# A change to a kernel

A Trainium2 kernel in Tile. Each change is traced through the code before it is run; then its result is given, and at the end why.

## The inputs

From the reference program:

~~~python
kernel_name = 'mk_gnn_resnorm_d2_gnn_r32_04fd47'
~~~

The reference program's inputs, by name, type and shape:

~~~text
x: float32 [3125, 128]
src: int32 [100000]
dst: int32 [100000]
edge_attr_16: float32 [100000, 16]
edge_type_4: int32 [100000]
L0_gnn_W: float32 [128, 128]
L0_gnn_b: float32 [128]
L1_gnn_rel_emb: float32 [4, 8]
L1_gnn_W_l: float32 [4, 128, 512]
L1_gnn_b_l: float32 [4, 512]
L1_gnn_W_r: float32 [4, 128, 512]
L1_gnn_b_r: float32 [4, 512]
L1_gnn_W_e: float32 [4, 24, 512]
L1_gnn_att: float32 [4, 4, 128]
L1_gnn_bias: float32 [4, 128]
L1_gnn_gate: float32 [4]
L1_gnn_g1: float32 [128]
L1_gnn_bt1: float32 [128]
L1_gnn_g2: float32 [128]
L1_gnn_bt2: float32 [128]
L1_gnn_Wf1: float32 [128, 256]
L1_gnn_bf1: float32 [256]
L1_gnn_Wf2: float32 [256, 128]
L1_gnn_bf2: float32 [128]
~~~

## The kernel

This version passes the check below. Parts that the changes do not touch are left out, as marked.

~~~python
from contextlib import ExitStack
import concourse.bass as bass
import concourse.tile as tile
from concourse import mybir
from concourse.bass import ds
from concourse.masks import make_identity
from concourse._compat import with_exitstack
F32 = mybir.dt.float32
I32 = mybir.dt.int32
U16 = mybir.dt.uint16
BF16 = mybir.dt.bfloat16
AF = mybir.ActivationFunctionType
OP = mybir.AluOpType
AX = mybir.AxisListType
ENG = mybir.EngineType
PSUM = bass.MemoryType.PSUM
DRAM = bass.MemoryType.DRAM
P = 128
N = 3125
E = 100000
F = 128
R = 4
H = 4
HC = H * F
DE = 16
DR = 8
NB = P - DE
NBLK = -(-N // NB)
# ... lines 29 to 33 left out
NT = (E + NK * (P - 1)) // P
NTC = -(-NT // P)
PW = 2 + DE
TW = HC + H
BIG = 1.0e30
EPS = 1.0e-5
SLOPE = 0.2
# ... lines 41 to 43 left out
def general(ctx: ExitStack, tc: tile.TileContext, a, out):
    nc = tc.nc
    NLAST = N - (NBLK - 1) * NB
    consts = ctx.enter_context(tc.tile_pool(name="consts", bufs=1))
    dram = ctx.enter_context(tc.tile_pool(name="dram", bufs=1, space=DRAM))
    sorted_d = dram.tile([P * NT, PW], F32, name="sorted_d")
    acc0_d = dram.tile([NT + 1, NB, F + 1], F32, name="acc0_d")
    h_d = dram.tile([NBLK * NB, F], F32, name="h_d")
    tab_d = dram.tile([NK, P, TW], F32, name="tab_d")
    acc1_d = dram.tile([NT + 1, NB, TW], F32, name="acc1_d")
    def bcast(src, n, parts):
        return bass.AP(tensor=src.tensor, offset=src.offset, ap=[[0, parts], [1, n]])
    ident = consts.tile([P, P], F32, name="ident")
# ... lines 57 to 60 left out
    ones = consts.tile([P, P], F32, name="ones")
# ... lines 62 to 69 left out
    with tc.tile_pool(name="srt", bufs=1) as srt, tc.tile_pool(name="srt2", bufs=3) as srt2, \
            tc.tile_pool(name="srtp", bufs=1, space=PSUM) as srtp:
# ... lines 72 to 100 left out
        nc.vector.scalar_tensor_tensor(key_b, blk, float(R), typ_i, op0=OP.mult, op1=OP.add)
# ... lines 102 to 168 left out
        for keep, of in ((keep0, blk_i), (keep1, key_f)):
# ... lines 170 to 196 left out
    edges = ctx.enter_context(tc.tile_pool(name="edges", bufs=1))
    sp = edges.tile([P, NT, PW], F32, name="sp")
    nc.sync.dma_start(sp, sorted_d.rearrange("(p t) w -> p t w", p=P))
    def src_of(t):
        return bass.IndirectOffsetOnAxis(ap=sp[:, t, 0:1].bitcast(I32), axis=0)
    h_all = edges.tile([NB, NBLK, F], F32, name="h_all")
    with tc.tile_pool(name="l0c", bufs=1) as l0c, tc.tile_pool(name="l0", bufs=4) as l0, \
            tc.tile_pool(name="l0p", bufs=4, space=PSUM) as l0p:
# ... lines 205 to 210 left out
        z0 = l0c.tile([NB, TW], F32, name="z0")
# ... lines 212 to 214 left out
        accp = l0.tile([NB, F + 1], F32, name="acc0")
# ... lines 216 to 223 left out
            ps = l0p.tile([NB, F + 1], F32, name="ps0")
            nc.tensor.matmul(ps, s, g, start=True, stop=True)
            acc = l0.tile([NB, F + 1], F32, name="acc0")
# ... lines 227 to 237 left out
        st = pool.tile([NB, 6], F32, name="bst", bufs=3)
        nc.vector.bn_stats(st, x)
        nc.vector.bn_aggr(mv, st)
    with tc.tile_pool(name="m0c", bufs=1) as m0c, tc.tile_pool(name="m0", bufs=3) as m0, \
            tc.tile_pool(name="m0p", bufs=2, space=PSUM) as m0p:
        w0 = m0c.tile([F, F], F32, name="w0")
        nc.sync.dma_start(w0, a["L0_gnn_W"])
        b0 = m0c.tile([NB, F], F32, name="b0")
        nc.sync.dma_start(b0, bcast(a["L0_gnn_b"], F, NB))
        r_all = m0c.tile([NB, NBLK, F], F32, name="r_all")
        mv = m0c.tile([NB, NBLK, 2], F32, name="mv0")
        for b in range(NBLK):
            n = NB if b < NBLK - 1 else NLAST
            xb = m0.tile([NB, F], F32, name="xb")
# ... lines 252 to 261 left out
            mean = m0.tile([NB, F], F32, name="mean")
# ... lines 263 to 282 left out
    l1c = ctx.enter_context(tc.tile_pool(name="l1c", bufs=1))
    wl = l1c.tile([F, R, TW], F32, name="wl")
    att = l1c.tile([P, R, HC], F32, name="att")
# ... lines 286 to 289 left out
    with tc.tile_pool(name="tbc", bufs=1) as tbc, tc.tile_pool(name="tb", bufs=2) as tb, \
            tc.tile_pool(name="tbp", bufs=2, space=PSUM) as tbp:
        wr = tbc.tile([F, R, TW], F32, name="wr")
        nc.scalar.dma_start(wr[:, :, :HC], a["L1_gnn_W_r"].rearrange("r f h -> f r h"))
        we = tbc.tile([DE, R, TW], F32, name="we")
        nc.scalar.dma_start(we[:, :, :HC], a["L1_gnn_W_e"][:, 0:DE, :].rearrange("r d h -> d r h"))
        cw = tbc.tile([DR + 2, R, HC], F32, name="cw")
# ... lines 297 to 299 left out
        cr = tbc.tile([DR + 2, R], F32, name="cr")
# ... lines 301 to 303 left out
        cb = tbc.tile([NB, R, TW], F32, name="cb")
        for r in range(R):
            cp = tbp.tile([NB, HC], F32, name="xp")
# ... lines 307 to 309 left out
        def with_att(w, n):
            for r in range(R):
                tmp = tb.tile([P, HC], F32, name="tmp")
# ... lines 313 to 322 left out
        for b in range(NBLK):
            htp = tbp.tile([F, NB], F32, name="htp")
            nc.tensor.transpose(htp, h_all[:, b], ident[:NB, :NB])
            ht = tb.tile([F, NB], F32, name="ht")
            nc.scalar.activation(ht, htp, AF.Copy)
            row = tb.tile([NB, R, TW], F32, name="row")
            xa = tbp.tile([NB, R, H], F32, name="xa")
            for r in range(R):
                xp = tbp.tile([NB, HC], F32, name="xp")
# ... lines 332 to 336 left out
    with tc.tile_pool(name="at", bufs=3) as at, tc.tile_pool(name="atp", bufs=1, space=PSUM) as atp:
# ... lines 338 to 340 left out
        mp = at.tile([NB, H], F32, name="m", bufs=6)
        nc.vector.memset(mp, -BIG)
        chain = {"acc": accp, "m": mp}
        def stage_a(t):
            d = T[t] = {}
            d["hs"] = at.tile([P, F], F32, name="hs", bufs=9)
            nc.gpsimd.indirect_dma_start(
                out=d["hs"], out_offset=None, in_=h_d,
                in_offset=src_of(t))
# ... lines 350 to 384 left out
        def stage_d(t):
# ... lines 386 to 389 left out
            tm = at.tile([NB, H], F32, name="tm")
# ... lines 391 to 394 left out
            me = at.tile([NB, H], F32, name="meff")
# ... lines 396 to 438 left out
    with tc.tile_pool(name="fc", bufs=1) as fc, tc.tile_pool(name="fw", bufs=1) as fw, \
            tc.tile_pool(name="fp", bufs=2, space=PSUM) as fp:
# ... lines 441 to 472 left out
        for b in range(NBLK):
# ... lines 474 to 507 left out
            tmp = fw.tile([NB, F], F32, name="tmp")
# ... lines 509 to 513 left out
        for b in range(NBLK):
# ... lines 515 to 518 left out
            tp = fp.tile([F, NB], F32, name="hm")
# ... lines 520 to 556 left out
WW = 16
UQ, UP = 80, 152
WA = 32
WQ = 64
TT = 784
TR = 112
TC = TT // TR
GT = 8
NGR = TT // GT
NQ = TT // 4
NP = 3200
NB2 = NP // P
NPW = NP + WQ
XW = HC + H
RW = 4 * P + 2
LO = -1.0e28
class Ordered:
    def __init__(self, tc, engine):
        self.tc, self.engine, self.last = tc, engine, None
    def __getattr__(self, name):
        f = getattr(self.engine, name)
        def issue(*args, **kw):
            ins = f(*args, **kw)
            if self.last is not None:
                self.tc.add_manual_dep(ins.ins, self.last,
                                       mybir.DependencyInfo(mybir.DependencyClass.NoSync, mybir.DependencyReason.DATA),
                                       reason="order of issue")
            self.last = ins.ins.name
# ... lines 585 to 591 stand in the diff
@with_exitstack
def gnn_kernel(ctx: ExitStack, tc: tile.TileContext, a, out):
    nc = tc.nc
    fp_ = ctx.enter_context(tc.tile_pool(name="flag", bufs=1))
    flag = fp_.tile([1, 1], I32, name="flag")
    windows(tc, a, out, flag)
    v = nc.values_load(flag[0:1, 0:1], min_val=0, max_val=1,
                       skip_runtime_bounds_check_because="a comparison's result")
    with tc.If(v > 0):
        general(tc, a, out)
@with_exitstack
def windows(ctx: ExitStack, tc: tile.TileContext, a, out, flag):
    nc = tc.nc
    cst = ctx.enter_context(tc.tile_pool(name="cst", bufs=1))
    dram = ctx.enter_context(tc.tile_pool(name="fdram", bufs=1, space=DRAM))
    S = {}
    seg_d = S["seg_d"] = dram.tile([TT, P], BF16, name="seg_d")
    rm_d = S["rm_d"] = dram.tile([TT, RW], BF16, name="rm_d")
    fl_d = dram.tile([3, TT], F32, name="fl_d")
    eam_d = dram.tile([NQ, P, 512], F32, name="eam_d")
    xl_d = dram.tile([NP * R, XW], F32, name="xl_d")
    xr_d = dram.tile([NP * R * 2, HC], F32, name="xr_d")
    h_d = dram.tile([NB2, P, F], F32, name="fh_d")
    ident = cst.tile([P, P], F32, name="f_ident")
    loc_e = cst.tile([P, TT], BF16, name="loc_e")
    xli_e = S["xli_e"] = cst.tile([P, TT], I32, name="xli_e")
    typ_e = cst.tile([P, TT], BF16, name="typ_e")
    d0_i = S["d0_i"] = cst.tile([1, TT], I32, name="d0_i")
# ... lines 620 to 622 left out
    iw = cst.tile([P, P], F32, name="iw")
    pid = cst.tile([P, 1], I32, name="pid")
    ir = cst.tile([P, R], F32, name="ir")
    attw = cst.tile([P, H, 2, WA], F32, name="attw")
    vw = cst.tile([P, 2, WA], F32, name="vw")
    tng = cst.tile([P, TT, R], BF16, name="tng")
    rv = cst.tile([P, NQ], F32, name="rv")
    weh = cst.tile([P, HC], F32R, name="weh")
    wel = cst.tile([P, HC], F32R, name="wel")
    make_identity(nc, ident)
    nc.gpsimd.iota(iw, pattern=[[1, P]], base=0, channel_multiplier=0, allow_small_or_imprecise_dtypes=True)
    nc.gpsimd.iota(pid, pattern=[[0, 1]], base=0, channel_multiplier=1)
    nc.gpsimd.iota(ir, pattern=[[1, R]], base=0, channel_multiplier=0, allow_small_or_imprecise_dtypes=True)
    def bcast(src, n, parts):
        return bass.AP(tensor=src.tensor, offset=src.offset, ap=[[0, parts], [1, n]])
    def of_tile(t, col):
        return bass.IndirectOffsetOnAxis(ap=col[:, t:t + 1], axis=0)
    xr_n = xr_d.rearrange("(n k) c -> n k c", k=2 * R)
    def node(t, eng):
        return nc.values_load(d0_i[0:1, t:t + 1], engines=[eng], min_val=0, max_val=N - 1,
                              skip_runtime_bounds_check_because="a node's number")
    def onehot8(pool, g, w, ve=nc.vector):
        o = pool.tile([P, GT, w], F32, name="oh")
        ve.tensor_tensor(o, loc_e[:, g * GT:(g + 1) * GT].unsqueeze(2).to_broadcast([P, GT, w]),
                         iw[:, :w].unsqueeze(1).to_broadcast([P, GT, w]), op=OP.is_equal)
        return o
    def ints(pool, name, op, v, op2=None, v2=None):
        t = pool.tile([P, 1], I32, name=name)
        nc.vector.tensor_scalar(t, pid, v, v2, op0=op, op1=op2) if op2 else \
            nc.vector.tensor_scalar(t, pid, v, None, op0=op)
        f = pool.tile([P, 1], F32, name=name + "f")
        nc.vector.tensor_copy(f, t)
        return f
# ... lines 656 to 665 stand in the diff
            def rows(name, key, pad, eng):
                t = pr.tile([TR, TC, P], I32, name=name)
                nc.vector.memset(t[:, TC - 1], pad)
                v = a[key]
                eng.dma_start(t[:, :TC - 1], v[0:n0].rearrange("(c p e) -> p c e", p=TR, e=P))
                eng.dma_start(t[:full, TC - 1], v[n0:n0 + full * P].rearrange("(p e) -> p e", e=P))
                eng.dma_start(t[full:full + 1, TC - 1, :E - n0 - full * P],
                              v[n0 + full * P:E].rearrange("(o e) -> o e", o=1))
                return t
            def floats(name, t):
                f = pr.tile([TR, TC, P], F32, name=name)
                nc.vector.tensor_copy(f, t)
                return f
            def to_e(dst_t, f):
                for c0, c1 in ((0, 4), (4, TC)):
                    tp = prp.tile([P, 4, TR], F32, name="tp")
                    for c in range(c0, c1):
                        nc.tensor.transpose(tp[:, c - c0], f[:, c], ident[:TR, :TR])
                    nc.vector.tensor_copy(dst_t[:, c0 * TR:c1 * TR].rearrange("p (c t) -> p c t", t=TR),
                                          tp[:, :c1 - c0])
# ... lines 686 to 695 stand in the diff
            ones = pr.tile([P, 1], F32, name="ones")
            nc.vector.memset(ones, 1.0)
# ... lines 698 to 704 stand in the diff
            for i, e in enumerate((0, P - 1)):
                fp_ = prp.tile([TC, TR], F32, name="fp_")
                nc.tensor.transpose(fp_, dst[:, :, e], ident[:TR, :TR])
                nc.vector.tensor_copy(fl[:, i], fp_)
            ti = pr.tile([TC, TR], F32, name="ti")
            nc.gpsimd.iota(ti, pattern=[[1, TR]], base=0, channel_multiplier=TR,
                           allow_small_or_imprecise_dtypes=True)
            w0 = fl[:, 2]
            nc.vector.tensor_copy(w0, fl[:, 0])
            kd = pr.tile([TC, 2, TR], F32, name="kd")
            for k, t1 in ((2, 4 * UP), (4, 4 * UQ)):
                v0 = w0.rearrange("c (a k) -> c a k", k=k)
                df, mk = (kd[:, i].rearrange("c (a k) -> c a k", k=k) for i in range(2))
                nc.vector.tensor_scalar(kd[:, 1], ti, float(t1), None, op0=OP.is_lt)
                nc.vector.tensor_tensor(df, v0[:, :, 0:1].to_broadcast([TC, TR // k, k]), v0, op=OP.subtract)
                nc.vector.tensor_mul(df, df, mk)
                nc.vector.tensor_add(w0, w0, kd[:, 0])
            nc.sync.dma_start(fl_d.rearrange("i (c p) -> c i p", p=TR), fl)
            rfl = pr.tile([16, 3, TT], F32, name="rfl")
            nc.sync.dma_start(rfl.rearrange("p i t -> p (i t)"),
                              bass.AP(tensor=fl_d.tensor, offset=fl_d.offset, ap=[[0, 16], [1, 3 * TT]]))
            rF, rL, rB = (rfl[:, i] for i in range(3))
            wt = prp.tile([TR, TC], F32, name="fp_")
            nc.tensor.transpose(wt, w0, ident[:TC, :TC])
            loc = pr.tile([TR, TC, P], F32, name="loc")
            nc.vector.tensor_tensor(loc, dst, wt.unsqueeze(2).to_broadcast([TR, TC, P]), op=OP.subtract)
            to_e(loc_e, loc)
            lastt = E // P
# ... lines 733 to 739 left out
            tm = l0c.tile([P, TT, R], BF16, name="tmr")
            nc.vector.tensor_tensor(tm, typ_e.unsqueeze(2).to_broadcast([P, TT, R]),
                                    ir.unsqueeze(1).to_broadcast([P, TT, R]), op=OP.is_equal)
            seg = pr.tile([TR, TC, P], BF16, name="seg")
            nc.vector.scalar_tensor_tensor(seg, loc, float(R), typ, op0=OP.mult, op1=OP.add)
            nc.sync.dma_start(seg_d.rearrange("(c p) e -> p c e", p=TR), seg)
            rm = pr.tile([TR, TC, RW], BF16, name="rm")
            b, k, f, l = (rm[:, :, o:o + P] for o in (0, P + 2, 2 * P + 2, 3 * P + 2))
            nc.vector.memset(k[:, :, 0:1], 0.0)
            nc.vector.tensor_tensor(k[:, :, 1:], dst[:, :, 1:], dst[:, :, :P - 1], op=OP.is_equal)
            nc.vector.tensor_scalar(b, k, 1.0, BIG, op0=OP.subtract, op1=OP.mult)
            nc.vector.memset(rm[:, :, P:P + 2], -BIG)
            nsr = pr.tile([TR, TC], F32, name="nsr")
            nc.vector.tensor_tensor(nsr, dst[:, :, 0], dst[:, :, P - 1], op=OP.not_equal)
            nc.vector.tensor_tensor(src, dst, dst[:, :, 0:1].to_broadcast([TR, TC, P]), op=OP.is_equal)
            nc.vector.tensor_tensor(f, src, nsr.unsqueeze(2).to_broadcast([TR, TC, P]), op=OP.mult)
            nc.vector.tensor_tensor(l, dst, dst[:, :, P - 1:].to_broadcast([TR, TC, P]), op=OP.is_equal)
            nc.sync.dma_start(rm_d.rearrange("(c p) x -> p c x", p=TR), rm)
            nc.vector.tensor_tensor(src[:, :, 1:], dst[:, :, 1:], dst[:, :, :P - 1], op=OP.is_lt)
            nc.vector.tensor_reduce(bad[:TR, 0:1], src[:, :, 1:], AX.XY, OP.add)
            sj = pr.tile([1, TT], F32, name="sj")
            def count(j, n):
                nc.vector.tensor_reduce(bad[0:1, j:j + 1], sj[:, :n], AX.X, OP.add)
            rF4, rL4 = (x[0:1].rearrange("p (u i) -> p u i", i=4) for x in (rF, rL))
            for j, (w, x, y) in enumerate((
                    (W, rF[0:1], rL[0:1]), (WQ - WW + 1, rF4[:, :, 0], rF4[:, :, 3]),
                    (WW, rF4[:, :UQ, 0], rL4[:, :UQ, 3]), (WW, rF[0:1, 4 * UQ:4 * UP:2], rL[0:1, 4 * UQ + 1:4 * UP:2]))):
                n = x.shape[1]
                nc.vector.scalar_tensor_tensor(sj[:, :n], x, float(w - 1), y, op0=OP.add, op1=OP.is_lt)
                count(1 + j, n)
            nc.vector.tensor_tensor(sj[:, :TT - 1], rF[0:1, 1:], rL[0:1, :TT - 1], op=OP.is_lt)
# ... lines 771 to 778 stand in the diff
            nc.vector.tensor_reduce(bs, bp, AX.X, OP.add)
            nc.vector.tensor_scalar(flag, bs, 0.0, None, op0=OP.is_gt)
            lk = pr.tile([16, TT, 2], F32, name="lk")
            nc.vector.memset(lk[:, 0, 0:1], 0.0)
            nc.vector.tensor_tensor(lk[:, 1:, 0], rF[:, 1:], rL[:, :TT - 1], op=OP.is_equal)
            nc.vector.tensor_tensor(lk[:, :, 1], rF, rL, op=OP.is_equal)
            lkf = lk.rearrange("p t i -> p (t i)")
            nc.vector.tensor_scalar(tb[:, :2 * TT], lkf, 1.0, BIG, op0=OP.subtract, op1=OP.mult)
            nc.vector.memset(tb[:, 2 * TT:], -BIG)
            nc.vector.tensor_copy(tk, lkf)
            nsv = ns2.rearrange("p (t i) -> p t i", i=2)
            nc.vector.memset(nsv[:, :, 1], 1.0)
# ... lines 791 to 1008 stand in the diff
            tc.tile_pool(name="atp", bufs=1, space=PSUM) as atp:
        p64, p16 = ints(ac, "p64", OP.logical_shift_right, 1), ints(ac, "p16", OP.bitwise_and, 15)
        p4, pi = ints(ac, "p4", OP.bitwise_and, 3), ints(ac, "pi", OP.logical_shift_right, 5)
        pu = ints(ac, "pu", OP.logical_shift_right, 2, OP.bitwise_and, 4)
        ph = ints(ac, "ph", OP.logical_shift_right, 2, OP.bitwise_and, 3)
        pq = ac.tile([P, 1], F32, name="pq")
        nc.vector.tensor_add(pq, pi, pu)
        pqh = ac.tile([P, 1], F32, name="pqh")
        nc.vector.scalar_tensor_tensor(pqh, pq, float(H), ph, op0=OP.mult, op1=OP.add)
        def sel(name, n, f):
            t = ac.tile([P, n], F32, name=name)
            nc.vector.tensor_scalar(t, iw[:, :n], f, None, op0=OP.is_equal)
            return t
        hrsel, qm, rsum, rsel = sel("hrsel", 16, p16), sel("qm", GT, pq), sel("rsum", 32, pqh), sel("rsel", R, p4)
        tps = atp.tile([16, P], F32, name="row", bufs=2)
        nc.tensor.transpose(tps, hrsel, ident)
# ... lines 1025 to 1027 left out
        nc.scalar.dma_start(gw, bcast(a["L1_gnn_gate"], R, P))
        gs = ac.tile([P, 2], F32, name="gs")
        nc.vector.tensor_reduce(gs[:, 0:1], gw, AX.X, OP.max)
        nc.vector.tensor_scalar(gw, gw, gs[:, 0:1], None, op0=OP.subtract)
        nc.scalar.activation(gw, gw, AF.Exp)
        nc.vector.tensor_reduce(gs[:, 1:2], gw, AX.X, OP.add)
        nc.vector.reciprocal(gs[:, 1:2], gs[:, 1:2])
# ... lines 1035 to 1040 left out
        RG, EG = 3, 2 * GT
# ... lines 1042 to 1049 left out
        Q, G = {}, {}
        pe, ve, act, pool, sp = (Ordered(tc, e) for e in (nc.tensor, nc.vector, nc.scalar, nc.gpsimd, nc.sync))
# ... lines 1052 to 1054 left out
        def load_rows(u):
# ... lines 1056 to 1058 left out
            d["sg"] = at.tile([P, 512], BF16, name="sg", bufs=3)
            sv = S["seg_d"][u * 4:u * 4 + 4, :]
            sp.dma_start(d["sg"], bass.AP(tensor=sv.tensor, offset=sv.offset, ap=[[0, P], [1, 512]]))
            if u % 2 == 0:
                g = G[u // 2] = {}
                g["rm"] = at.tile([P, RW], BF16, name="rm", bufs=5)
                rv_ = S["rm_d"][u * 4:u * 4 + 8, :]
# ... lines 1066 to 1076 left out
        def load(u):
            d = Q[u]
            d["xl"] = at.tile([P, 4, XW], F32, name="xl", bufs=10)
            for i in range(4):
                pool.indirect_dma_start(out=d["xl"][:, i], out_offset=None, in_=xl_d,
                                        in_offset=of_tile(u * 4 + i, S["xli_e"]))
        def onehots(u):
            d = Q[u]
            d["oh"] = at.tile([P, 512], F32R, name="oht", bufs=2)
            ve.tensor_scalar(d["oh"], d["sg"], p64, None, op0=OP.is_equal)
# ... lines 1087 to 1160 left out
        def ends_p(g):
            d = G[g]
            d["xp"] = atp.tile([16, GT, 4], F32, name="sm_p")
            pe.matmul(d["xp"], hrsel, d["x"], start=True, stop=True)
        def ends(g):
            xp = G[g]["xp"]
# ... lines 1167 to 1172 left out
        def joint(g):
            c0, n = g * 2 * GT, min(WJ, 2 * TT - g * 2 * GT)
            k0 = g % RG * EG
# ... lines 1176 to 1230 left out
        def joined4(g):
            d = G[g]
            wp = d["wp"]
            oh = onehot8(at, g, WA, ve)
# ... lines 1235 to 1245 left out
        def spread(u):
            d = Q[u]
            d["ohq"] = at.tile([P, P], F32, name="ohq")
            ve.tensor_scalar(d["ohq"], iw, rv[:, u:u + 1], None, op0=OP.is_equal)
# ... lines 1250 to 1253 left out
        def add_sums_p(u):
            d = Q[u]
            d["fo"] = atp.tile([P, P], F32, name="fo")
            pe.matmul(d["fo"], d["ags"], d["ohq"], start=True, stop=True)
        def add_sums(u):
            fo = Q.pop(u)["fo"]
# ... lines 1260 to 1306 left out
    with tc.tile_pool(name="fc", bufs=1) as fc, tc.tile_pool(name="fw", bufs=3) as fw, \
            tc.tile_pool(name="fp", bufs=2, space=PSUM) as fp:
# ... lines 1309 to 1336 left out
        def stats(mv, x):
            st = fw.tile([P, 6], F32, name="fst")
            nc.vector.bn_stats(st, x)
            nc.vector.bn_aggr(mv, st)
# ... lines 1341 to 1351 left out
            tmp = fw.tile([P, F], F32, name="tmp")
# ... lines 1353 to 1417 left out
~~~

## The check

Each version is built for the chip and then run in the instruction-level simulator with its race detector on. The run must end, and the outputs must be finite and agree with the reference within bounds. A version can fail by a data race, a semaphore race, a deadlock, NaN or inf, wrong values, a read of memory that it has not written, or a refusal by the build. The simulator fills memory that was never written with NaN and refuses most reads of bytes that still belong to an earlier tile. Tile gives a tile its slot at its first write; tiles of one tag take their slots in the order in which the code first writes them, while other ready work may be reordered; a deadlock over slots is found when the kernel is built.

## Change 1, to the kernel above

~~~diff
--- before.py
+++ after.py
@@ -585,7 +585,7 @@
             return ins
         return issue
 def behind(b):
-    return min(NGR, -(-int(TT * (P * (b + 1) / N) ** 0.5 + 6) // GT))
+    return min(NQ, -(-int(TT * (P * (b + 1) / N) ** 0.5 + 6) // 4))
 def windows_of(u):
     k = 4 if u < UQ else 2 if u < UP else 1
     return [(i, k) for i in range(0, 4, k)]
@@ -656,10 +656,12 @@
     with tc.tile_pool(name="l0c", bufs=1) as l0c:
         acc0 = l0c.tile([P, 2, NPW], F32, name="acc0")
         src_e = l0c.tile([P, TT], I32, name="src_e")
-        xgs = {}
+        XG = 24
+        xg = l0c.tile([P, XG, F + 1], F32, name="xg")
+        nc.vector.memset(xg[:, :, F:], 1.0)
+        pool = Ordered(tc, nc.gpsimd)
         def gather(t):
-            xgs[t] = l0c.tile([P, F], F32, name="xg", bufs=24)
-            nc.gpsimd.indirect_dma_start(out=xgs[t], out_offset=None, in_=a["x"], in_offset=of_tile(t, src_e))
+            pool.indirect_dma_start(out=xg[:, t % XG, :F], out_offset=None, in_=a["x"], in_offset=of_tile(t, src_e))
         with tc.tile_pool(name="pr", bufs=1) as pr, tc.tile_pool(name="prp", bufs=2, space=PSUM) as prp:
             n0 = (TC - 1) * TR * P
             full = (E - n0) // P
@@ -686,10 +688,10 @@
             srci = rows("srci", "src", 0, nc.scalar)
             dsti = rows("dsti", "dst", N - 1, nc.sync)
             typi = rows("typi", "edge_type_4", R, nc.scalar)
-            thr = pr.tile([1, NGR], F32, name="thr")
+            thr = pr.tile([1, NQ], F32, name="thr")
             nc.vector.memset(thr, 0.0)
             for b in range(NB2):
-                if behind(b) < NGR:
+                if behind(b) < NQ:
                     nc.vector.memset(thr[:, behind(b):behind(b) + 1], float(P * (b + 1)))
             bad = pr.tile([P, 8], F32, name="bad")
             nc.vector.memset(bad, 0.0)
@@ -698,7 +700,7 @@
             nc.vector.memset(acc0, 0.0)
             src = floats("src", srci)
             to_e(src_e, src)
-            for t in range(16):
+            for t in range(XG):
                 gather(t)
             dst = floats("dst", dsti)
             fl = pr.tile([TC, 3, TR], F32, name="fl")
@@ -771,8 +773,8 @@
             count(5, TT - 1)
             nc.vector.tensor_tensor(sj[:, :NGR - 2], rF[0:1, 2 * GT::GT], rL[0:1, GT - 1:TT - 2 * GT:GT], op=OP.is_le)
             count(6, NGR - 2)
-            nc.vector.tensor_tensor(sj[:, :NGR], rF[0:1, ::GT], thr, op=OP.is_lt)
-            count(7, NGR)
+            nc.vector.tensor_tensor(sj[:, :NQ], rF4[:, :, 0], thr, op=OP.is_lt)
+            count(7, NQ)
             bp = prp.tile([1, 8], F32, name="bp", bufs=1)
             nc.tensor.matmul(bp, ones, bad, start=True, stop=True)
             bs = pr.tile([1, 1], F32, name="bs")
@@ -791,218 +793,272 @@
             nc.vector.tensor_scalar(nsv[:, :, 0], lk[:, :, 1], -1.0, 1.0, op0=OP.mult, op1=OP.add)
         with tc.tile_pool(name="m0c", bufs=1) as m0c, tc.tile_pool(name="l0", bufs=2) as l0, \
                 tc.tile_pool(name="l0e", bufs=1) as l0e, tc.tile_pool(name="m0", bufs=2) as m0, \
-                tc.tile_pool(name="l0p", bufs=2, space=PSUM) as l0p, \
+                tc.tile_pool(name="l0p", bufs=1, space=PSUM) as l0p, \
                 tc.tile_pool(name="m0p", bufs=1, space=PSUM) as m0p:
-            ones = l0e.tile([P, P], F32, name="fones")
-            nc.vector.memset(ones, 1.0)
+            pe, ve, act, sp = (Ordered(tc, e) for e in (nc.tensor, nc.vector, nc.scalar, nc.sync))
+            one = l0e.tile([1, 1], F32, name="one")
+            nc.vector.memset(one, 1.0)
+            jobs = {}
+            def at_step(s, eng, f):
+                jobs.setdefault((s, eng), []).append(f)
             def bank():
                 return l0p.tile([P, 4, P], F32, name="mp")
-            def edge_weights():
-                we = l0e.tile([P, HC], F32, name="fwe")
-                attr = l0e.tile([P, HC], F32, name="attr")
-                for i in range(2):
-                    for r in range(R):
-                        p0 = r * 2 * DE + i * DE
-                        nc.sync.dma_start(we[p0:p0 + DE], a["L1_gnn_W_e"][r, 0:DE, :])
-                        nc.sync.dma_start(attr[p0:p0 + DE], bcast(a["L1_gnn_att"][r], HC, DE))
-                nc.scalar.activation(weh, we, AF.Copy)
-                nc.vector.tensor_sub(wel, we, weh.bitcast(F32))
-                nc.vector.tensor_mul(attr, attr, we)
-                v2 = l0e.tile([P, H], F32, name="v2")
-                nc.vector.tensor_reduce(v2, attr.rearrange("p (h c) -> p h c", h=H), AX.X, OP.add)
-                nc.vector.tensor_scalar(v2, v2, SLOPE, None, op0=OP.mult)
-                arow = l0e.tile([R * H, F], F32, name="arow")
-                nc.sync.dma_start(arow, a["L1_gnn_att"].rearrange("r h c -> (r h) c"))
-                atp_ = bank()[:, 0, :R * H]
-                nc.tensor.transpose(atp_, arow, ident[:R * H, :R * H])
-                nc.vector.memset(attw, 0.0)
-                nc.vector.memset(vw, 0.0)
-                for i in range(2):
-                    nc.vector.tensor_copy(vw[:, i, 16 * i:16 * i + 16].rearrange("p (h r) -> p h r", r=R),
-                                          v2.unsqueeze(2).to_broadcast([P, H, R]))
-                    for h in range(H):
-                        nc.vector.tensor_scalar(attw[:, h, i, 16 * i + 4 * h:16 * i + 4 * h + 4],
-                                                atp_.rearrange("p (r h) -> p h r", r=R)[:, h], 1.0 - SLOPE, None,
-                                                op0=OP.mult)
-            def places():
-                fb = l0e.tile([P, TT], F32, name="fb")
-                nc.sync.dma_start(fb, bcast(fl_d[2:3, :], TT, P))
-                fbv = fb.rearrange("p (u i) -> p u i", i=4)
-                p5, p31 = ints(l0e, "p5", OP.logical_shift_right, 5), ints(l0e, "p31", OP.bitwise_and, 31)
-                i4 = l0e.tile([P, 4], F32, name="i4")
-                nc.vector.tensor_scalar(i4, iw[:, :4], p5, None, op0=OP.is_equal)
-                nc.vector.tensor_scalar(rv, fbv[:, :, 0], -1.0, p31, op0=OP.mult, op1=OP.add)
-                for i in range(4):
-                    nc.vector.scalar_tensor_tensor(rv, fbv[:, :, i], i4[:, i:i + 1], rv, op0=OP.mult, op1=OP.add)
-            def rows_of_sources():
-                nc.vector.tensor_scalar_min(xli_e, typ_e, float(R - 1))
-                nc.vector.scalar_tensor_tensor(xli_e, src_e, R, xli_e, op0=OP.mult, op1=OP.add)
-                nc.vector.tensor_scalar(tng, tm, 1.0, BIG, op0=OP.subtract, op1=OP.mult)
+            we, attr = (m0.tile([P, HC], F32, name="xf") for _ in range(2))
+            arow = l0e.tile([R * H, F], F32, name="arow")
+            fb = l0e.tile([P, TT], F32, name="fb")
             w0 = m0c.tile([F, F], F32, name="w0")
             b0 = m0c.tile([P, F], F32, name="b0")
             wl = m0c.tile([F, R, XW], F32, name="wl")
             wr = m0c.tile([F, R, HC], F32, name="wr")
             cl = m0c.tile([P, R, XW], F32, name="cl")
             cb = m0c.tile([P, R, HC], F32, name="cb")
-            def table_weights():
-                nc.sync.dma_start(w0, a["L0_gnn_W"])
-                nc.sync.dma_start(b0, bcast(a["L0_gnn_b"], F, P))
-                nc.sync.dma_start(wl[:, :, :HC], a["L1_gnn_W_l"].rearrange("r f h -> f r h"))
-                nc.sync.dma_start(wr, a["L1_gnn_W_r"].rearrange("r f h -> f r h"))
-                nc.sync.dma_start(cl[:, :, :HC], bass.AP(tensor=a["L1_gnn_b_l"].tensor, offset=a["L1_gnn_b_l"].offset,
-                                                         ap=[[0, P], [HC, R], [1, HC]]))
-                cr = l0e.tile([DR + 1, R], F32, name="cr")
-                nc.vector.memset(cr, 1.0)
+            cr = l0e.tile([DR + 1, R], F32, name="cr")
+            nc.vector.memset(cr, 1.0)
+            def load_edge_weights():
+                for i in range(2):
+                    for r in range(R):
+                        p0 = r * 2 * DE + i * DE
+                        sp.dma_start(we[p0:p0 + DE], a["L1_gnn_W_e"][r, 0:DE, :])
+                        sp.dma_start(attr[p0:p0 + DE], bcast(a["L1_gnn_att"][r], HC, DE))
+                sp.dma_start(arow, a["L1_gnn_att"].rearrange("r h c -> (r h) c"))
+                sp.dma_start(fb, bcast(fl_d[2:3, :], TT, P))
+            def load_table_weights():
+                sp.dma_start(w0, a["L0_gnn_W"])
+                sp.dma_start(b0, bcast(a["L0_gnn_b"], F, P))
+                sp.dma_start(wl[:, :, :HC], a["L1_gnn_W_l"].rearrange("r f h -> f r h"))
+                sp.dma_start(wr, a["L1_gnn_W_r"].rearrange("r f h -> f r h"))
+                sp.dma_start(cl[:, :, :HC], bass.AP(tensor=a["L1_gnn_b_l"].tensor, offset=a["L1_gnn_b_l"].offset,
+                                                    ap=[[0, P], [HC, R], [1, HC]]))
                 with nc.allow_non_contiguous_dma(reason="32 values"):
-                    nc.sync.dma_start(cr[0:DR, :], a["L1_gnn_rel_emb"].rearrange("r d -> d r"))
-                for r in range(R):
-                    at_ = l0e.tile([P, HC], F32, name="att")
-                    nc.sync.dma_start(at_, bcast(a["L1_gnn_att"][r], HC, P))
-                    nc.vector.tensor_scalar(at_, at_, SLOPE, None, op0=OP.mult)
-                    for w in (wl, cl):
-                        tmp = l0e.tile([P, HC], F32, name="tmp")
-                        nc.vector.tensor_mul(tmp, w[:, r, :HC], at_)
-                        nc.vector.tensor_reduce(w[:, r, HC:XW], tmp.rearrange("p (h c) -> p h c", h=H), AX.X, OP.add)
-                    cw = l0e.tile([DR + 1, HC], F32, name="cw")
-                    nc.sync.dma_start(cw[0:DR], a["L1_gnn_W_e"][r, DE:DE + DR, :])
-                    nc.sync.dma_start(cw[DR:DR + 1], bcast(a["L1_gnn_b_r"][r], HC, 1))
+                    sp.dma_start(cr[0:DR, :], a["L1_gnn_rel_emb"].rearrange("r d -> d r"))
+            def edge_weights():
+                act.activation(weh, we, AF.Copy)
+                ve.tensor_sub(wel, we, weh.bitcast(F32))
+                ve.tensor_mul(attr, attr, we)
+                v2 = l0e.tile([P, H], F32, name="v2")
+                ve.tensor_reduce(v2, attr.rearrange("p (h c) -> p h c", h=H), AX.X, OP.add)
+                ve.tensor_scalar(v2, v2, SLOPE, None, op0=OP.mult)
+                atp_ = bank()[:, 0, :R * H]
+                pe.transpose(atp_, arow, ident[:R * H, :R * H])
+                ve.memset(attw, 0.0)
+                ve.memset(vw, 0.0)
+                for i in range(2):
+                    ve.tensor_copy(vw[:, i, 16 * i:16 * i + 16].rearrange("p (h r) -> p h r", r=R),
+                                   v2.unsqueeze(2).to_broadcast([P, H, R]))
+                    for h in range(H):
+                        ve.tensor_scalar(attw[:, h, i, 16 * i + 4 * h:16 * i + 4 * h + 4],
+                                         atp_.rearrange("p (r h) -> p h r", r=R)[:, h], 1.0 - SLOPE, None, op0=OP.mult)
+            def places():
+                fbv = fb.rearrange("p (u i) -> p u i", i=4)
+                i4 = l0e.tile([P, 4], F32, name="i4")
+                ve.tensor_scalar(i4, iw[:, :4], p5, None, op0=OP.is_equal)
+                ve.tensor_scalar(rv, fbv[:, :, 0], -1.0, p31, op0=OP.mult, op1=OP.add)
+                for i in range(4):
+                    ve.scalar_tensor_tensor(rv, fbv[:, :, i], i4[:, i:i + 1], rv, op0=OP.mult, op1=OP.add)
+            def rows_of_sources():
+                ve.tensor_scalar_min(xli_e, typ_e, float(R - 1))
+                ve.scalar_tensor_tensor(xli_e, src_e, R, xli_e, op0=OP.mult, op1=OP.add)
+                ve.tensor_scalar(tng, tm, 1.0, BIG, op0=OP.subtract, op1=OP.mult)
+            def linear_weights(r, w):
+                def f():
+                    at_ = m0.tile([P, HC], F32, name="xf")
+                    sp.dma_start(at_, bcast(a["L1_gnn_att"][r], HC, P))
+                    tmp = m0.tile([P, HC], F32, name="tmp", bufs=1)
+                    ve.tensor_mul(tmp, w[:, r, :HC], at_)
+                    ve.tensor_reduce(w[:, r, HC:XW], tmp.rearrange("p (h c) -> p h c", h=H), AX.X, OP.add)
+                    ve.tensor_scalar(w[:, r, HC:XW], w[:, r, HC:XW], SLOPE, None, op0=OP.mult)
+                return f
+            def constant(r):
+                def f():
+                    cw = m0.tile([P, HC], F32, name="xf")[:DR + 1]
+                    sp.dma_start(cw[0:DR], a["L1_gnn_W_e"][r, DE:DE + DR, :])
+                    sp.dma_start(cw[DR:DR + 1], bcast(a["L1_gnn_b_r"][r], HC, 1))
                     cp = bank().rearrange("p a b -> p (a b)")
-                    nc.tensor.matmul(cp, cr[:, r:r + 1].to_broadcast([DR + 1, P]), cw, start=True, stop=True)
-                    nc.scalar.activation(cb[:, r], cp, AF.Copy)
-            def chunk(c):
-                rows = l0.tile([TR, P * DE], F32, name="earow", bufs=1)
+                    pe.matmul(cp, cr[:, r:r + 1].to_broadcast([DR + 1, P]), cw, start=True, stop=True)
+                    act.activation(cb[:, r], cp, AF.Copy)
+                return f
+            p5, p31 = ints(l0e, "p5", OP.logical_shift_right, 5), ints(l0e, "p31", OP.bitwise_and, 31)
+            load_edge_weights()
+            load_table_weights()
+            for i, f in enumerate([edge_weights, rows_of_sources] +
+                                  [linear_weights(r, w) for r in range(R) for w in (wl, cl)] +
+                                  [constant(r) for r in range(R)]):
+                at_step(4 + i, "ve", f)
+            ees, erows = {}, {}
+            def load_chunk(c):
+                rows = erows[c] = l0e.tile([TR, P * DE], F32, name="earow")
                 v = a["edge_attr_16"].rearrange("e d -> (e d)")
                 w = P * DE
                 o = c * TR * w
                 full = min(TR, (E * DE - o) // w)
                 if full < TR:
-                    nc.vector.memset(rows, 0.0)
-                nc.sync.dma_start(rows[:full], v[o:o + full * w].rearrange("(p x) -> p x", x=w))
+                    ve.memset(rows, 0.0)
+                sp.dma_start(rows[:full], v[o:o + full * w].rearrange("(p x) -> p x", x=w))
                 if full < TR:
                     rest = E * DE - o - full * w
-                    nc.sync.dma_start(rows[full:full + 1, :rest],
-                                      v[o + full * w:E * DE].rearrange("(q x) -> q x", q=1))
-                rv = rows.rearrange("p (e d) -> p d e", d=DE)
-                ee = l0.tile([P, TR, 2, DE], F32, name="ee")
+                    sp.dma_start(rows[full:full + 1, :rest],
+                                 v[o + full * w:E * DE].rearrange("(q x) -> q x", q=1))
+            def turn_chunk(c, k0):
+                if k0 == 0:
+                    ees[c] = l0.tile([P, TR, 2, DE], F32, name="ee")
+                rv_, ee = erows[c].rearrange("p (e d) -> p d e", d=DE), ees[c]
+                tp = bank()[:, :, :TR]
+                for k in range(4):
+                    pe.transpose(tp[:, k], rv_[:, k0 + k], ident[:TR, :TR])
+                hi = ee[:, :, 0, k0:k0 + 4]
+                tv = tp.rearrange("p k t -> p t k")
+                act.activation(hi.bitcast(F32R), tv, AF.Copy)
+                ve.tensor_sub(ee[:, :, 1, k0:k0 + 4], tv, hi)
+            QC = TR // 4
+            load_chunk(0)
+            for k0 in range(0, DE, 4):
+                turn_chunk(0, k0)
+            for c in range(1, TC):
+                at_step(QC * (c - 1) + 3, "sp", lambda c=c: load_chunk(c))
                 for k0 in range(0, DE, 4):
-                    tp = bank()[:, :, :TR]
-                    for k in range(4):
-                        nc.tensor.transpose(tp[:, k], rv[:, k0 + k], ident[:TR, :TR])
-                    hi = ee[:, :, 0, k0:k0 + 4]
-                    tv = tp.rearrange("p k t -> p t k")
-                    nc.scalar.activation(hi.bitcast(F32R), tv, AF.Copy)
-                    nc.vector.tensor_sub(ee[:, :, 1, k0:k0 + 4], tv, hi)
-                return ee
-            def masked(u, ee):
-                i0 = u * 4 % TR
-                m = l0.tile([P, 4, R, 2 * DE], F32, name="em", bufs=4)
-                ev = ee[:, i0:i0 + 4].rearrange("p t s d -> p t (s d)")
-                nc.vector.tensor_tensor(m, ev.unsqueeze(2).to_broadcast([P, 4, R, 2 * DE]),
-                                        tm[:, u * 4:u * 4 + 4].unsqueeze(3).to_broadcast([P, 4, R, 2 * DE]),
-                                        op=OP.mult)
-                return m
-            def turned(u, m):
-                mp = bank()
+                    at_step(QC * c - 9 + k0 // 2, "ve", lambda c=c, k0=k0: turn_chunk(c, k0))
+            X = {}
+            def onehot4(u):
+                o = X["oh", u] = l0.tile([P, 4, WA], F32, name="oh")
+                ve.tensor_tensor(o, loc_e[:, 4 * u:4 * u + 4].unsqueeze(2).to_broadcast([P, 4, WA]),
+                                 iw[:, :WA].unsqueeze(1).to_broadcast([P, 4, WA]), op=OP.is_equal)
+            def masked(u):
+                c, i0 = u // QC, u * 4 % TR
+                m = X["em", u] = l0.tile([P, 4, R, 2 * DE], F32, name="em", bufs=3)
+                ev = ees[c][:, i0:i0 + 4].rearrange("p t s d -> p t (s d)")
+                ve.tensor_tensor(m, ev.unsqueeze(2).to_broadcast([P, 4, R, 2 * DE]),
+                                 tm[:, u * 4:u * 4 + 4].unsqueeze(3).to_broadcast([P, 4, R, 2 * DE]), op=OP.mult)
+            def turned(u):
+                mp, m = bank(), X.pop(("em", u))
                 for q in range(4):
-                    nc.tensor.transpose(mp[:, q], m[:, q].rearrange("p r x -> p (r x)"), ident)
-                em = l0.tile([P, 4, P], F32R, name="emt", bufs=3)
-                nc.scalar.activation(em, mp, AF.Copy)
-                nc.sync.dma_start(eam_d[u], em.bitcast(F32).rearrange("p q e -> p (q e)"))
-            xl_v = xl_d.rearrange("(b p r) w -> b p r w", p=P, r=R)
+                    pe.transpose(mp[:, q], m[:, q].rearrange("p r x -> p (r x)"), ident)
+                em = X["emt", u] = l0.tile([P, 4, P], F32R, name="emt", bufs=4)
+                act.activation(em, mp, AF.Copy)
+            def keep(u):
+                sp.dma_start(eam_d[u], X.pop(("emt", u)).bitcast(F32).rearrange("p q e -> p (q e)"))
+            def sums0(u):
+                o = X.pop(("oh", u))
+                sg = l0p.tile([P, F + 1], F32, name="sg")
+                for i in range(4):
+                    t = 4 * u + i
+                    pe.matmul(sg[i * WA:(i + 1) * WA], o[:, i], xg[:, t % XG], start=True, stop=True)
+                    if t + XG < TT:
+                        gather(t + XG)
+                g = X["sgs", u] = l0.tile([P, F + 1], F32, name="sgs")
+                act.activation(g, sg, AF.Copy)
+            def spread0(u):
+                q = X["ohq", u] = l0.tile([P, WQ], F32, name="ohq")
+                ve.tensor_scalar(q, iw[:, :WQ], rv[:, u:u + 1], None, op0=OP.is_equal)
+            def out0(u):
+                g, q = X.pop(("sgs", u)), X.pop(("ohq", u))
+                fo = X["fo", u] = l0p.tile([P, 2, WQ], F32, name="fo")
+                pe.matmul(fo[:, 0], g[:, :F], q, start=True, stop=True)
+                pe.matmul(fo[:, 1], g[:, F:].to_broadcast([P, P]), q, start=True, stop=True)
+            def add0(u):
+                n = node(4 * u, ENG.DVE)
+                ve.tensor_tensor(acc0[:, :, ds(n, WQ)], acc0[:, :, ds(n, WQ)], X.pop(("fo", u)), op=OP.add)
+            xl_v = xl_d.rearrange("(b p r) w -> b p (r w)", p=P, r=R)
             xr_v = xr_d.rearrange("(b p r s) w -> b p r (s w)", p=P, r=R, s=2)
-            def block(b):
+            def block(b, s):
                 n = min(P, N - b * P)
-                bs = slice(b * P, (b + 1) * P)
-                xb = m0.tile([P, F], F32, name="xb")
-                if n < P:
-                    nc.vector.memset(xb, 0.0)
-                nc.scalar.dma_start(xb[:n], a["x"][b * P:b * P + n, :])
-                me = m0.tile([P, 2, P], F32, name="me")
-                nc.vector.tensor_copy(me, acc0[:, :, bs])
-                mw = m0p.tile([P, F + 1], F32, name="mw")
-                nc.tensor.matmul(mw[:, :F], me[:, 0], w0, start=True, stop=True)
-                nc.tensor.matmul(mw[:, F:], me[0:1, 1], ones[0:1, 0:1], start=True, stop=True)
-                dg = m0.tile([P, 1], F32, name="dg")
-                nc.vector.tensor_scalar_max(dg, mw[:, F:], 1.0)
-                nc.vector.reciprocal(dg, dg)
-                z = m0.tile([P, F], F32, name="z0")
-                nc.vector.scalar_tensor_tensor(z, mw[:, :F], dg, b0, op0=OP.mult, op1=OP.add)
-                ng = m0.tile([P, F], F32, name="ng")
-                nc.vector.tensor_scalar_min(ng, z, 0.0)
-                nc.scalar.activation(ng, ng, AF.Exp)
-                nc.vector.tensor_scalar(z, z, 0.0, -1.0, op0=OP.max, op1=OP.add)
-                nc.vector.tensor_add(z, z, xb)
-                nc.vector.tensor_add(z, z, ng)
-                st = m0.tile([P, 6], F32, name="bst")
-                nc.vector.bn_stats(st, z)
-                mv = m0.tile([P, 2], F32, name="mv")
-                nc.vector.bn_aggr(mv, st)
-                nc.vector.tensor_scalar(mv[:, 1:2], mv[:, 1:2], EPS, None, op0=OP.add)
-                nc.scalar.activation(mv[:, 1:2], mv[:, 1:2], AF.Sqrt)
-                nc.vector.reciprocal(mv[:, 1:2], mv[:, 1:2])
-                y = m0.tile([P, F], F32, name="y0")
-                nc.vector.tensor_scalar(y, z, mv[:, 0:1], mv[:, 1:2], op0=OP.subtract, op1=OP.mult)
-                nc.scalar.dma_start(h_d[b], y)
-                htp = m0p.tile([P, F], F32, name="mw")
-                nc.tensor.transpose(htp, y, ident)
-                ht = m0.tile([P, F], F32, name="ht")
-                nc.scalar.activation(ht, htp, AF.Copy)
-                xa = m0p.tile([P, R, H], F32, name="mw")
+                d = {}
+                def new(name, shape, bufs=3, dt=F32):
+                    d[name] = m0.tile(shape, dt, name=name, bufs=bufs)
+                    return d[name]
+                def take():
+                    xb = new("xb", [P, F])
+                    if n < P:
+                        ve.memset(xb, 0.0)
+                    sp.dma_start(xb[:n], a["x"][b * P:b * P + n, :])
+                    ve.tensor_copy(new("me", [P, 2, P], 2), acc0[:, :, b * P:(b + 1) * P])
+                def mean():
+                    mw = m0p.tile([P, F + 1], F32, name="mw")
+                    pe.matmul(mw[:, :F], d["me"][:, 0], w0, start=True, stop=True)
+                    pe.matmul(mw[:, F:], d["me"][0:1, 1], one, start=True, stop=True)
+                    dg = new("dg", [P, 1])
+                    ve.tensor_scalar_max(dg, mw[:, F:], 1.0)
+                    ve.reciprocal(dg, dg)
+                    z = new("z0", [P, F])
+                    ve.scalar_tensor_tensor(z, mw[:, :F], dg, b0, op0=OP.mult, op1=OP.add)
+                    ve.tensor_scalar_min(new("ng", [P, F]), z, 0.0)
+                    ve.tensor_scalar(z, z, 0.0, -1.0, op0=OP.max, op1=OP.add)
+                    ve.tensor_add(z, z, d["xb"])
+                def stats():
+                    z = d["z0"]
+                    ve.tensor_add(z, z, d["ng"])
+                    st = m0.tile([P, 6], F32, name="bst")
+                    ve.bn_stats(st, z)
+                    mv = new("mv", [P, 2])
+                    ve.bn_aggr(mv, st)
+                    ve.tensor_scalar(mv[:, 1:2], mv[:, 1:2], EPS, None, op0=OP.add)
+                def scaled():
+                    mv = d["mv"]
+                    ve.reciprocal(mv[:, 1:2], mv[:, 1:2])
+                    ve.tensor_scalar(new("y0", [P, F]), d["z0"], mv[:, 0:1], mv[:, 1:2],
+                                     op0=OP.subtract, op1=OP.mult)
+                def turn():
+                    sp.dma_start(h_d[b], d["y0"])
+                    htp = m0p.tile([P, F], F32, name="mw")
+                    pe.transpose(htp, d["y0"], ident)
+                    act.activation(new("ht", [P, F]), htp, AF.Copy)
+                def lin():
+                    xa = m0p.tile([P, R, H], F32, name="mw")
+                    for r in range(R):
+                        pe.matmul(xa[:, r], d["ht"], wl[:, r, HC:], start=True, stop=True)
+                    ve.tensor_add(new("xlr", [P, R, XW], 2)[:, :, HC:], xa, cl[:, :, HC:])
+                def table(r):
+                    xp = m0p.tile([P, HC], F32, name="xp", bufs=4)
+                    pe.matmul(xp, d["ht"], wl[:, r, :HC], start=True, stop=True)
+                    xq = m0p.tile([P, HC], F32, name="xp", bufs=4)
+                    pe.matmul(xq, d["ht"], wr[:, r], start=True, stop=True)
+                    ve.tensor_add(d["xlr"][:, r, :HC], xp, cl[:, r, :HC])
+                    d["xf", r] = m0.tile([P, HC], F32, name="xf")
+                    ve.tensor_add(d["xf", r], xq, cb[:, r])
+                    d["xh", r] = m0.tile([P, 2, HC], F32R, name="xh")
+                    act.activation(d["xh", r][:, 0], d["xf", r], AF.Copy)
+                def half(r):
+                    xh = d["xh", r]
+                    ve.tensor_sub(xh[:, 1], d["xf", r], xh[:, 0].bitcast(F32))
+                    sp.dma_start(xr_v[b][:, r], xh.bitcast(F32).rearrange("p s w -> p (s w)"))
+                at_step(s, "ve", take)
+                at_step(s + 1, "ve", mean)
+                at_step(s + 2, "act", lambda: act.activation(d["ng"], d["ng"], AF.Exp))
+                at_step(s + 3, "ve", stats)
+                at_step(s + 4, "act", lambda: act.activation(d["mv"][:, 1:2], d["mv"][:, 1:2], AF.Sqrt))
+                at_step(s + 5, "ve", scaled)
+                at_step(s + 6, "ve", turn)
+                at_step(s + 7, "ve", lin)
                 for r in range(R):
-                    nc.tensor.matmul(xa[:, r], ht, wl[:, r, HC:], start=True, stop=True)
-                for r in range(R):
-                    xl = m0.tile([P, XW], F32, name="xlr", bufs=3)
-                    xp = m0p.tile([P, HC], F32, name="xp", bufs=3)
-                    nc.tensor.matmul(xp, ht, wl[:, r, :HC], start=True, stop=True)
-                    nc.vector.tensor_add(xl[:, :HC], xp, cl[:, r, :HC])
-                    nc.vector.tensor_add(xl[:, HC:], xa[:, r], cl[:, r, HC:])
-                    nc.sync.dma_start(xl_v[b][:, r], xl)
-                    xq = m0p.tile([P, HC], F32, name="xp", bufs=3)
-                    nc.tensor.matmul(xq, ht, wr[:, r], start=True, stop=True)
-                    xf = m0.tile([P, HC], F32, name="xf")
-                    xh = m0.tile([P, 2, HC], F32R, name="xh", bufs=3)
-                    nc.vector.tensor_add(xf, xq, cb[:, r])
-                    nc.scalar.activation(xh[:, 0], xf, AF.Copy)
-                    nc.vector.tensor_sub(xh[:, 1], xf, xh[:, 0].bitcast(F32))
-                    nc.scalar.dma_start(xr_v[b][:, r], xh.bitcast(F32).rearrange("p s w -> p (s w)"))
-            CG = TR // GT
-            extra = {1: edge_weights, 3: table_weights, 5: places, 6: rows_of_sources}
-            ees, ms, late = {0: chunk(0)}, {}, {}
-            for g in range(NGR + 1):
-                if g < NGR:
-                    if g % CG == CG // 2 and g // CG + 1 < TC:
-                        ees[g // CG + 1] = chunk(g // CG + 1)
-                    oh = onehot8(l0, g, WW)
-                    for u in (2 * g, 2 * g + 1):
-                        ms[u] = masked(u, ees[g // CG])
-                    ps = l0p.tile([P, 2, GT, WW], F32, name="ps0")
-                    wins = [(4 * j + i, k) for j in range(2) for i, k in windows_of(2 * g)]
-                    k = wins[0][1]
-                    for i in range(k):
-                        nc.tensor.matmul(ps[:, 1, ::k], ones, oh[:, i::k], start=(i == 0), stop=(i == k - 1))
-                    for q0, k in wins:
-                        for q in range(q0, q0 + k):
-                            t = g * GT + q
-                            if t not in xgs:
-                                gather(t)
-                            nc.tensor.matmul(ps[:, 0, q0], xgs.pop(t), oh[:, q], start=(q == q0), stop=(q == q0 + k - 1))
-                            if q % 4 == 0 and g > 0:
-                                u = 2 * (g - 1) + q // 4
-                                turned(u, ms.pop(u))
-                else:
-                    for u in sorted(ms):
-                        turned(u, ms[u])
-                if g in extra:
-                    extra[g]()
-                if g > 0:
-                    for q, k in late["wins"]:
-                        d = node((g - 1) * GT + q, ENG.DVE)
-                        nc.vector.tensor_tensor(acc0[:, :, ds(d, WW)], acc0[:, :, ds(d, WW)], late["ps"][:, :, q],
-                                                op=OP.add)
-                    for b in range(NB2):
-                        if behind(b) == g:
-                            block(b)
-                late["ps"], late["wins"] = ps, wins
+                    at_step(s + 7 + r, "ve", lambda r=r: table(r))
+                    at_step(s + 8 + r, "half", lambda r=r: half(r))
+                at_step(s + 12, "sp", lambda: sp.dma_start(xl_v[b], d["xlr"].rearrange("p r w -> p (r w)")))
+            for b in range(NB2):
+                block(b, behind(b) + 1)
+            places()
+            onehot4(0)
+            masked(0)
+            last = max(s for s, _ in jobs)
+            for s in range(last + 1):
+                for e in ("sp", "half"):
+                    for f in jobs.pop((s, e), []):
+                        f()
+                if s < NQ:
+                    turned(s)
+                if 0 < s <= NQ:
+                    keep(s - 1)
+                    out0(s - 1)
+                if s + 1 < NQ:
+                    onehot4(s + 1)
+                    masked(s + 1)
+                for e in ("ve", "act"):
+                    for f in jobs.pop((s, e), []):
+                        f()
+                if s < NQ:
+                    spread0(s)
+                if 0 < s <= NQ:
+                    add0(s - 1)
+                if s < NQ:
+                    sums0(s)
     acc1 = ctx.enter_context(tc.tile_pool(name="ac1", bufs=1)).tile([P, NPW], F32, name="acc1")
     nc.vector.memset(acc1, 0.0)
     with tc.tile_pool(name="ac", bufs=1) as ac, tc.tile_pool(name="at", bufs=2) as at, \
~~~

### Trace

**Step 1. Hunks.**
- `behind(b)` counts quads of 4 tiles, with cap NQ = 196.
- The `xg` tag of 24 tiles becomes one tile [P, 24, 129] with a ones column. Gathers go through an ordered `pool`.
- `thr` gets NQ entries, the first gather burst becomes 24, and check 7 compares `rF4[:, :, 0]`.
- The layer 0 loop becomes a step schedule (`at_step`, `jobs`) with ordered queues. `l0p` drops to bufs=1. New tags include `sg`, `fo`, `sgs`, `ohq`; `xlr`, `xh`, `em`, `emt` are resized.

**Step 2. PSUM space.** `l0p` holds mp, sg and fo, one bank each. `m0p` holds mw in 1 bank and xp in 4. The total is 8 of 8. `prp` has closed, so this fits.

**Step 3. SBUF space, in bytes per partition, 32-byte padding.**
- cst, printed tiles: 512+1568+3136+1568+3136+512+32+32+1024+256+6272+800+4096 = 22944.
- l0c: 26112+3136+12384+6272 = 47904.
- m0c: 512+512+8256+8192+8256+8192 = 33920.
- l0: oh 1024, ee 28672, em 6144, emt 8192, sgs 1088, ohq 512 = 45632.
- l0e: about 12096.
- m0: xf 4096, tmp 2048, xb 1536, me 2048, z0/ng/y0/ht 6144, small ones 256, xlr 16512, xh 8192 = 40832.

The sum is 203328, plus 32 for `flag`. The same sum for the old version is about 201504, so growth is near 1.8 KB. The Trainium skill's SBUF page gives 224 KiB less a 16 KiB scratch, about 208 KiB. Lines 620 to 622 are left out. They must hold `tb`, `tk`, `ns2` of about 1568 columns. Three fp32 tiles (18816) would have broken the old version, so bf16, about 9440, is the consistent size. That gives about 212800, just under that limit. Nothing printed shows an overflow, but the margin is thin.

**Step 4. Gather ring.** Tile t uses slot t % 24. The first burst fills 0..23. At u = 0, matmul 0 reads slot 0, then `gather(24)` rewrites slot 0, traced after the reader. At u = 190, t = 760 gives t+24 = 784, which is not < TT, so the gathers end at 783. The ones column is written once by `memset(xg[:, :, F:], 1.0)`, and gathers write only `:F`. There is no unwritten read.

**Step 5. Are the four sums in one `sg` bank safe?** Outputs start at partitions 0, 32, 64, 96, each 32 wide, every one start=True. The Trainium skill's PSUM page says the clear covers bank × written quadrants, so each stays separate. In `fo`, two start=True matmuls share quadrants, but each is a finished single-matmul group and only bits are cleared. Data stands.

**Step 6. Placement arithmetic.** Partition p of `sg` is tile 4u+(p>>5), offset p&31. `rv` = p31 − w0(4u) + w0(4u+i), so `iw[:, :64] == rv` puts it relative to `node(4u)`. Check 2 limits a quad's span to 48 and loc stays under 16, so every real row lands below 64. Rows of `rv` ≥ 64 match nothing and carry zero sums. The largest start, 3124, plus 64 is 3188 ≤ 3264. The handling of padded edges near `lastt` is left out. The widened one-hot (32) has the width that `joined4` already uses.

**Step 7. Does `take` see complete sums?** Block 0 has behind = 41, s = 42. Step 42 runs "ve" jobs before `add0(41)`; `add0(40)` was at step 41. Check 7 says quad 41 starts at node ≥ 128. Block 24 has s = 197, and `add0(195)` ran at 196. Complete. If the data fails the check, `flag` sends it to `general`.

**Step 8. Chunks.** `turn_chunk(1, ·)` is at 19, 21, 23, 25, and `masked(28)` is issued at step 27. `load_chunk(2)` at 31 follows the last read of chunk 1's rows at 25. ee of chunk 2 starts at 47; chunk 0's last use was at 26. The last chunk has full = 109, with a memset before the DMAs. All written.

**Step 9. Can a slot wait close a cycle?** Per-step tags:
- oh has s and s+1 live, bufs 2.
- em: `turned(s)` precedes `masked(s+1)`.
- ohq and sgs are read by `out0` before the next write.
- fo is written and read inside one step.
- mp, sg and mw are begun and finished inside one function.
- `we` and `attr` take both `xf` slots until step 4; `linear_weights` starts at 6, constants end at 17, tables start at 49.

**Step 10. Overlapping blocks.** The last starts s are 180, 185, 189, 193, 197, 197. At step 198 block 22's `scaled` comes before `mean` of 23 and 24, so z0 needs at most 3. me has 2 live with bufs 2. ht of 23 and 24 is written at 203 after block 22's table(3). xf and xh have 2 live, and `half` runs before the next `table`.

xlr lives from s+7 to s+12 with bufs 2. At step 204, block 22 (DMA at step 205), 23 and 24 would be three. Block 24's add in `lin` waits for block 22's output DMA, traced later. Does that DMA depend on this add? Its data was finished by table(3) at 203. Its sp predecessors end with block 22's half(3), whose `tensor_sub` stands earlier on ve than `lin` of 24. No edge leads back; sp can issue it while ve waits. A delay, not a cycle.

**Step 11. Weights and operands.** `w[:, r, HC:XW]` is summed then scaled by SLOPE, equal to the old order up to rounding. wl, cl and cb are ready by step 17, before `lin` at 49. `xl_v` merges r and w, whose strides are contiguous, matching xlr's 2064 columns. xb of block 24 (n = 53) is memset first. `one` is written before `mean`. No GpSimd or DMA operand is in PSUM, and each vector op has one PSUM input at most; `tensor_sub` takes `tv` from PSUM and `hi` from SBUF.

**Step 12. Races.** The gathers, `acc0` updates with a register offset and the shared banks are all Tile tiles, so data edges carry semaphores, except between two TensorE instructions, which get queue order only. The NoSync edges only add order along the trace. The reads of `fl_d`, including `fb`, follow its write.

**Step 13. Weighing.** No wrong index, unwritten read or cycle was found. The riskiest new access is block 24's xlr, closed by `at_step(s + 12, "sp", ...)` of block 22 being free of ve's later work. The remaining doubt is the SBUF total, tight with three lines unseen. The forecast is a pass, with a build refusal over space as the main alternative.

Verdict before the run: it passes the check (chance of passing: 73 in 100).

### Result

The version passed the check.

## Why change 1 passed

A near version read memory that it had not written, or went out of bounds:

~~~text
RuntimeError: Attempt to read data for sbuf tensor rv_85 (id: 21) accessed memory that's uninitialized
~~~

From that version to this one:

~~~diff
--- before.py
+++ after.py
@@ -881,5 +881,5 @@
             load_edge_weights()
             load_table_weights()
-            for i, f in enumerate([places, edge_weights, rows_of_sources] +
+            for i, f in enumerate([edge_weights, rows_of_sources] +
                                   [linear_weights(r, w) for r in range(R) for w in (wl, cl)] +
                                   [constant(r) for r in range(R)]):
@@ -1035,4 +1035,5 @@
             for b in range(NB2):
                 block(b, behind(b) + 1)
+            places()
             onehot4(0)
             masked(0)
~~~

The place that breaks most easily is the first use of `rv`. Step 0 of the new loop already calls `spread0(0)`, whose `ve.tensor_scalar(q, iw[:, :WQ], rv[:, u:u + 1], ...)` reads `rv`, and only `places()` writes that tile. In this version `places()` is called just before `onehot4(0)`, ahead of the loop. Its inputs are ready: `load_edge_weights()` has issued the load of `fb`, and `p5` and `p31` exist. The reads then depend on a traced write.

The near version had `places` first in the list placed by `at_step(4 + i, "ve", f)`, so it was traced at step 4. The reads of `spread0(0)` to `spread0(3)` came before any write, and the `ve` order chain kept the later write behind them. The message names `rv_85` as uninitialized; the reader is likely `spread0(0)`, since no instruction is named.

In the old kernel `places` ran at `g` = 5, and that was safe because layer 0 added `late["ps"]` directly and never read `rv`. From the check and the message: the simulator refuses such a read of bytes never written; and in straight code, outside run-time loops, the data dependency that Tile itself adds to a read can only point to a write already traced.

On a chip. No chip run of this version is shown, and a pass in the simulator leaves that open.

The trace in hindsight. The forecast was right. Recounting gave the same values for the space sums (203328 and 201504), `behind(0)` = 41, the chunk steps 19 to 25, and the starts 180 to 197.

Step 6 worked out what `rv` holds but never asked who writes it before `spread0(0)`. Step 13's "unwritten read" verdict therefore left the real risk unclosed and named `xlr` instead. Step 3 guessed the sizes of tiles in left-out lines, and step 6 left padding open; its "loc stays under 16" also needs the left-out `W` for the last quads. The pass settles that the build found room and no slot cycle, and that the values agree.

To carry over. When a restructured loop starts using a tile that was formerly needed only later, find the call that writes it and compare its step with the first read's step, counting from step 0.
